# A change to a kernel

A Trainium2 kernel in raw Bass. Each change is traced through the code before it is run; then its result is given, and at the end why.

## The inputs

The reference program's inputs, by name, type and shape:

~~~text
x: float32 [2, 512, 128]
ctx_768: float32 [2, 154, 96]
mask_1x1xSxS2_bk0: bool [1, 1, 512, 154]
L0_xattn_ln_gamma: float32 [128]
L0_xattn_ln_beta: float32 [128]
L0_xattn_Wq: float32 [128, 1024]
L0_xattn_Wkv: float32 [96, 2048]
L0_xattn_Wo: float32 [1024, 128]
L0_xattn_bo: float32 [128]
L0_ffn_gate_w: float32 [8, 128]
L0_ffn_up_w: float32 [8, 128, 128]
L0_ffn_up_b: float32 [8, 128]
L0_ffn_down_w: float32 [8, 128, 128]
L0_ffn_down_b: float32 [8, 128]
L0_ffn_sh_up_w: float32 [128, 128]
L0_ffn_sh_up_b: float32 [128]
L0_ffn_sh_down_w: float32 [128, 128]
L0_ffn_sh_down_b: float32 [128]
L1_xattn_Wq: float32 [128, 512]
L1_xattn_Wk: float32 [96, 512]
L1_xattn_Wv: float32 [96, 512]
L1_xattn_Wo: float32 [512, 128]
L1_xattn_bo: float32 [128]
L1_ffn_Wq: float32 [128, 128]
L1_ffn_Wk: float32 [128, 128]
L1_ffn_Wv: float32 [128, 128]
L1_ffn_Wo: float32 [128, 128]
L1_ffn_g1: float32 [128]
L1_ffn_b1: float32 [128]
L1_ffn_g2: float32 [128]
L1_ffn_b2: float32 [128]
L1_ffn_Wg: float32 [128, 8]
L1_ffn_W1: float32 [8, 128, 64]
L1_ffn_W2: float32 [8, 64, 128]
~~~

## The kernel

This version passes the check below. Parts that the changes do not touch are left out, as marked.

~~~python
import struct
from contextlib import ExitStack
import concourse.bass as bass
from concourse import mybir
F32 = mybir.dt.float32
BF16 = mybir.dt.bfloat16
U32 = mybir.dt.uint32
ALU = mybir.AluOpType
ACT = mybir.ActivationFunctionType
AX = mybir.AxisListType
P = 128
EPS = 1e-5
MINUS_ONES = struct.unpack("<f", bytes([0x80, 0xBF] * 2))[0]
BLOCKED = -float(2.0 ** 100)
LARGEST = float(2.0 ** 127)
def build(nc, t, out):
    B, S, D = t["x"].shape
    _, T, C = t["ctx_768"].shape
    QT = S // P
    R = T - P
    STRIP = 32
    G4 = 4
    DH = 64
    H0 = t["L0_xattn_Wq"].shape[1] // DH
    H1 = t["L1_xattn_Wq"].shape[1] // DH
    E = t["L0_ffn_up_w"].shape[0]
    HS, DS = 16, 8
    XSCALE = float(DH) ** -0.5
    SSCALE = float(DS) ** -0.5
    EH = t["L1_ffn_W1"].shape[2]
    TP = P + STRIP
    assert (B, S, D, DH, QT) == (2, 512, 128, 64, 4) and R <= STRIP and HS * DS == D and 2 * EH == P
    assert C <= P
    ctx = ExitStack()
    with ctx:
        def sb(name, shape, dt=F32):
            return ctx.enter_context(nc.sbuf_tensor(name, shape, dt))
        def sem(name):
            return ctx.enter_context(nc.semaphore(name))
        class Room:
            def __init__(self, tensor):
                self.tensor, self.used = tensor, 0
            def take(self, n, dt=F32):
                v = self.tensor[:, self.used:self.used + n]
                self.used += n
                return v if dt is F32 else v.bitcast(dt)
        NPT = 16
        R1 = sb("R1", [P, 2 * (E + 1), S])
        PT = R1[:, 0:NPT, :]
        PSLOTS = 8
        prob = sb("prob", [P, PSLOTS, G4 * TP])
        turned = sb("turned", [P, 3, S])
        rests = sb("rests", [P, 2, S])
        late = prob[:, :, :].rearrange("p i k -> p (i k)")
        x = sb("x", [P, B, QT, D])
        OT = late[:, 0:2 * S].rearrange("p (c s) -> p c s", s=S)
# ... lines 57 to 71 left out
        ctxr = turned[0:STRIP, 2, B * C:2 * B * C].rearrange("p (b c) -> p b c", b=B)
        ctxT = sb("ctxT", [C, B, TP])
        masku = sb("masku", [P, QT, T], mybir.dt.uint8)
        maskb = sb("maskb", [P, QT, T])
        Wqk = sb("Wqk", [P, 2, D])
        allow = sb("allow", [P, QT, 2])
        class Layer:
            pass
        upw = sb("upw", [P, E + 1, P])
        dnw = sb("dnw", [P, E + 1, D])
        xa = []
        for n, H in enumerate((H0, H1)):
            a = Layer()
            a.n, a.H, a.G, a.C2 = n, H, H // G4, H // 2
            words = H * DH + H // 2 * D + H // 2 * B * T + B * a.G * (G4 + 1) * D
            if n == 0:
                words += H // 2 * B * TP
                words = max(words, (B + 3 + 2 + B * HS // 4 + B * HS // 4) * S + B * QT * HS * STRIP)
            a.words = words
            a.space = sb(f"space{n}", [P, words])
            m = Room(a.space)
            a.Wk = sb(f"Wk{n}", [P, H * DH])
            a.Wv = sb(f"Wv{n}", [P, H * DH])
            a.Wq = m.take(H * DH)
            a.Wo = m.take(H // 2 * D).rearrange("p (c d) -> p c d", d=D)
            a.KT = m.take(H // 2 * B * T).rearrange("p (c b k) -> p c b k", c=H // 2, b=B)
            a.VO = m.take(B * a.G * (G4 + 1) * D).rearrange("p (b g k d) -> p b g k d", b=B, g=a.G, d=D)
            if n == 0:
                VT = m.take(H // 2 * B * TP).rearrange("p (c b k) -> p c b k", c=H // 2, b=B)
            step = E + 1 if n == 0 else H // 2
            a.QT = [R1[:, step * b:step * b + H // 2, :] for b in range(B)]
            a.tiles = [(b, q, g) for b in range(B) for q in range(QT) for g in range(a.G)]
            a.t0 = B * QT * (H0 // G4) * n
            a.r0 = B * QT * n
            xa.append(a)
        tiles = [(a, t) for a in xa for t in range(len(a.tiles))]
        def hidden(n, b):
            if n == 0:
                return R1[:, (E + 1) * b:(E + 1) * (b + 1), :]
            return xa[1].space[:, E // 2 * S * b:E // 2 * S * (b + 1)].rearrange("p (c s) -> p c s", s=S)
        mx = sb("mx", [P, 2, QT, G4])
        nm = sb("nm", [P, 4, G4])
# ... lines 114 to 140 left out
        m = Room(xa[0].space)
        y = m.take(B * QT * D).rearrange("p (b q d) -> p b q d", b=B, q=QT)
        qk = [[m.take(S // 2, BF16) for _ in range(3)] for _ in range(2)]
        qkr = m.take(2 * S).rearrange("p (i s) -> p i s", i=2)
        stackq = [m.take(HS // 2 * S // 2, BF16).rearrange("p (c s) -> p c s", s=S) for _ in range(B)]
        stackk = [m.take(HS // 2 * S // 2, BF16).rearrange("p (c s) -> p c s", s=S) for _ in range(B)]
        TERMS = 6 * DS
        wide_v = QT * HS * STRIP
        m.used = xa[0].words - B * wide_v
        VS = [m.take(wide_v) for _ in range(B)]
        VS = [v.rearrange("p (q h d) -> p q h d", q=QT, h=HS) for v in VS]
        m = Room(late)
        m.used = 2 * S
        OS = m.take(2 * S).rearrange("p (i s) -> p i s", i=2)
        On = m.take(QT * HS * DS).rearrange("p (q h d) -> p q h d", q=QT, h=HS)
        zs = sb("zs", [P, 2, QT, G4])
        scratch = nc.dram_tensor("parts_scratch", [B, 2, 6, P, S], BF16).ap()
        pS = [ctx.enter_context(nc.psum_tensor(f"pS{i}", [P, 1024], F32)) for i in range(2)]
        pT = [ctx.enter_context(nc.psum_tensor(f"pT{i}", [P, 512], F32)) for i in range(2)]
        pC = [ctx.enter_context(nc.psum_tensor(f"pC{i}", [P, 512], F32)) for i in range(2)]
        BANK = {f"{r}{i}": b[i] for r, b in (("S", pS), ("T", pT), ("C", pC)) for i in range(2)}
        FULL = {n: sem(f"{n}_full") for n in BANK}
        FREE = {n: sem(f"{n}_free") for n in BANK}
        RING = {"S": ("S0", "S1"), "T": ("T0", "T1"), "C": ("C0", "C1"), "W": ("T0", "T1", "C1"), "A": ("C0",),
# ... lines 165 to 168 left out
        W = {k: sem(f"ld_{k}") for k in ("x0", "x1", "ctx", "rows", "first", "mask", "Wq0", "Wk0", "Wv0", "Wo0", "bo",
# ... lines 170 to 199 left out
        p_used = sem("p_used")
        stored = sem("stored")
        chain = {e: sem(f"{e}_chain") for e in ("dve", "act", "pool")}
        links = dict.fromkeys(chain, 0)
        block = ctx.enter_context(nc.Block())
        units = [(b, g) for b in range(B) for g in range(HS // G4)]
        PAIRS = [[(2, 1)] * QT] + [[(1, 1)] * QT] * 3 + [[(1, 1), (1, 1), (1, 0), (1, 0)], [(1, 1)] * QT,
                                                         [(1, 0), (1, 0), (0, 0), (0, 0)], [(0, 0)] * QT]
        PARKS = (3, 4)
        TERM_ROWS = (((0, slice(0, 3)), (1, slice(3, 5)), (2, slice(5, 6))),
                     ((0, slice(0, 4, 3)), (0, slice(5, 6)), (1, slice(1, 5, 3)), (2, slice(2, 3))))
        STACK_PARTS = ((0, slice(0, 2)), (0, slice(2, 8)), (1, slice(0, 4)), (1, slice(4, 8)))
        def filled(eng, key):
            bank, turn = at[key]
            eng.wait_ge(FULL[bank], turn + 1)
            return BANK[bank]
        def freed(key):
            return FREE[at[key][0]]
        def taken(eng, key):
            eng.wait_ge(freed(key), at[key][1] + 1)
        def link(eng, name, ins):
            links[name] += 1
            ins.then_inc(chain[name], 1)
            eng.wait_ge(chain[name], links[name])
        CHUNK = (0, P, 3 * P, 4 * P)
        PIECES = ((0, 0, 0, 0, slice(0, 128)), (1, 1, 1, 0, slice(32, 160)),
                  (0, 0, 1, 0, slice(128, 160)), (1, 0, 0, 0, slice(64, 160)),
                  (0, 1, 1, 32, slice(0, 32)), (1, 1, 0, 96, slice(0, 32)),
                  (0, 1, 1, 64, slice(32, 96)), (1, 0, 2, 64, slice(0, 64)),
                  (0, 1, 2, 0, slice(96, 160)))
        @block.tensor
        def _(pe):
            mm = nc.tensor.matmul
            tr = nc.tensor.transpose
            def claim(ring, key):
                bank = RING[ring][uses[ring] % len(RING[ring])]
                assert key not in at, key
                at[key] = (bank, turns[bank])
                if turns[bank]:
                    pe.wait_ge(FREE[bank], turns[bank])
                uses[ring] += 1
                turns[bank] += 1
                return BANK[bank]
            def warm(ring, count):
                bank = RING[ring][uses[ring] % len(RING[ring])]
                if turns[bank]:
                    pe.wait_ge(FREE[bank], turns[bank])
                for _ in range(count):
                    mm(BANK[bank][:, 0:S].rearrange("p (q k) -> p q k", q=QT), identb[:, :],
                       identb[:, :].unsqueeze(1).broadcast_to([P, QT, P]), start=True, stop=True)
            def full(key):
                return FULL[at[key][0]]
            def xt(stage, b, ring="C"):
                pe.wait_ge(xh_ready, stage * B + b + 1)
                ps = claim(ring, ("xT", stage, b))
                for q in range(QT):
                    last = tr(ps[:, q * P:(q + 1) * P], xh[:, b, q, :], ident[:, :])
                last.then_inc(full(("xT", stage, b)), 1)
            def context():
                pe.wait_ge(W["ctx"], 32)
                ps = claim("K", "ctxT")
                for b in range(B):
                    tr(ps[0:C, b * T:b * T + P], ctxm[:, b, :], ident[:, :])
                    last = tr(ps[0:C, b * T + P:(b + 1) * T], ctxr[0:R, b, :], ident[0:R, 0:R])
                last.then_inc(full("ctxT"), 1)
            def first_columns():
                pe.wait_ge(W["first"], 32)
                ps = claim("K", "cols0")
                tr(ps[:, 0:2], rows[0:2, :], ident[0:2, 0:2]).then_inc(full("cols0"), 1)
            def columns():
                pe.wait_ge(W["rows"], 16 * 6)
                ps = claim("T", "cols")
                tr(ps[:, 0:15], rows[0:15, :], ident[0:15, 0:15]).then_inc(full("cols"), 1)
                pe.wait_ge(W["gate"], 16)
                ps = claim("T", "gateT")
                tr(ps[:, 0:E], gwr[:, :], ident[0:E, 0:E]).then_inc(full("gateT"), 1)
            def context_rows(a, what, cs, ring):
# ... lines 277 to 282 left out
                if (what, n, cs[0]) == ("k", 0, 4):
                    pe.wait_ge(W["Wk0b"], 16)
                keys = T if what == "k" else TP
                for c in cs:
                    ps = claim(ring, (what + "T", n, c))
                    mm(ps[:, 0:B * keys].rearrange("p (b k) -> p b k", b=B), w[0:C, c * P:(c + 1) * P],
                       ctxT[:, :, 0:keys], start=True, stop=True).then_inc(full((what + "T", n, c)), 1)
            def folded_values(a, b, g):
                n = a.n
                if (b, g) == (0, 0):
                    pe.wait_ge(W[f"Wo{n}"], 16)
                for c in (2 * g, 2 * g + 1):
                    taken(pe, ("vT", n, c))
                ps = claim("S", ("vo", n, b, g))
                for i, j, k, o, keys in PIECES:
                    r, c = slice(DH * i, DH * (i + 1)), 2 * g + j
                    last = mm(ps[o:o + keys.stop - keys.start, 512 * i + D * k:512 * i + D * (k + 1)],
                              VT[r, c, b, keys], a.Wo[r, c, :], start=True, stop=True, skip_group_check=True)
                last.then_inc(full(("vo", n, b, g)), 1)
            def query(a, b, c, ring="T"):
                n = a.n
                if b == 0 and c == 0:
                    pe.wait_ge(W[f"Wq{n}"], 16)
                if (n, b, c) == (0, 0, 4):
                    pe.wait_ge(W["Wq0b"], 16)
                if c == 0:
                    taken(pe, ("xT", 2 * n, b))
                ps = claim(ring, ("q", n, b, c))
                mm(ps[:, :], a.Wq[:, c * P:(c + 1) * P], xT[:, b, :],
                   start=True, stop=True).then_inc(full(("q", n, b, c)), 1)
            def scores(a, t):
                n = a.n
# ... lines 315 to 321 left out
                for j in range(2):
                    for i in range(2):
                        r, c = slice(DH * i, DH * (i + 1)), 2 * g + j
                        last = mm(ps[:, 512 * i + T * j:512 * i + T * (j + 1)], a.QT[b][r, c, q * P:(q + 1) * P],
                                  a.KT[r, c, b, :], start=True, stop=True, skip_group_check=True)
                last.then_inc(full(("s", n, t)), 1)
            def turn(a, t):
                n, k = a.n, a.t0 + t
                pe.wait_ge(p_ready, k + 1)
                ps = claim("T", ("pt", n, t))
                for j in range(G4):
                    last = tr(ps[:, j * P:(j + 1) * P], prob[:, k % PSLOTS, CHUNK[j]:CHUNK[j] + P], ident[:, :])
                last.then_inc(full(("pt", n, t)), 1)
            def turn_rests(a, row):
                n = a.n
                ps = claim("T", ("pr", n, row))
                for g in range(a.G):
                    k = a.t0 + a.G * row + g
                    if n == 0 and row == 0 and g == 0:
                        pe.wait_ge(pads_ready, 1)
                    last = tr(ps[:, g * P:(g + 1) * P], prob[:, k % PSLOTS, 2 * P:3 * P], ident[:, :])
                last.then_inc(full(("pr", n, row)), 1)
            def values(a, t):
# ... lines 345 to 352 left out
                for j in range(G4):
                    last = mm(ps[:, 0:D], turned[:, k % 3, j * P:(j + 1) * P], a.VO[:, b, g, j, :],
                              start=(g == 0 and j == 0), stop=False, skip_group_check=True)
                last.then_inc(v_used, 1)
            def values_rests(a, row):
                n = a.n
                b = row // QT
                taken(pe, ("pr", n, row))
                ps = BANK[at[("o", n, row)][0]]
                for g in range(a.G):
                    last = mm(ps[:, 0:D], rests[:, (a.r0 + row) % 2, g * P:(g + 1) * P],
                              a.VO[:, b, g, G4, :], start=False, stop=(g == a.G - 1), skip_group_check=True)
                last.then_inc(full(("o", n, row)), 1)
            def step(a, t):
                if t + 2 < len(a.tiles):
                    scores(a, t + 2)
                turn(a, t)
                if t:
                    values(a, t - 1)
                    if t % a.G == 0:
                        values_rests(a, t // a.G - 1)
                if t % a.G == a.G - 1:
                    turn_rests(a, t // a.G)
            def last_step(a):
                values(a, len(a.tiles) - 1)
                values_rests(a, B * QT - 1)
# ... lines 379 to 436 left out
            def gate(n, b, ring="C"):
                taken(pe, ("xT", 1 + 3 * n, b))
                if n == 0:
                    taken(pe, "gateT")
                else:
                    pe.wait_ge(W["Wg"], 16)
                ps = claim(ring, ("gate", n, b))
                for q in range(QT):
                    last = mm(ps[:, q * E:(q + 1) * E], xT[:, b, q * P:(q + 1) * P],
                              gateT[:, :] if n == 0 else Wg[:, :], start=True, stop=True)
                last.then_inc(full(("gate", n, b)), 1)
            def up0(b, k):
                if k == 0:
                    pe.wait_ge(W["upw"], 32)
                ps = claim("S", ("up", 0, b, k))
                for i, e in enumerate(range(2 * k, min(2 * k + 2, E + 1))):
                    last = mm(ps[:, S * i:S * (i + 1)], upw[:, e, :], xT[:, b, :], start=True, stop=True)
                last.then_inc(full(("up", 0, b, k)), 1)
            def up1(b, e):
                if e == 0:
                    pe.wait_ge(W["W1"], 16)
                ps = claim("S", ("up", 1, b, e))
                for i in range(2):
                    w = W1[:, 4 * e + 2 * i:4 * e + 2 * i + 2, :].rearrange("p e h -> p (e h)")
                    last = mm(ps[:, S * i:S * (i + 1)], w, xT[:, b, :], start=True, stop=True)
                last.then_inc(full(("up", 1, b, e)), 1)
            def weight_rows(n, b, ring="C"):
                pe.wait_ge(cparts_ready, B * n + b + 1)
                ps = claim(ring, ("cT", n, b))
                for q in range(QT):
                    last = tr(ps[0:3 * E, q * 64:(q + 1) * 64].bitcast(BF16),
                              cparts[:, b, q, :, :].rearrange("p a e -> p (a e)"), identb[:, :])
                last.then_inc(full(("cT", n, b)), 1)
                if n == 0:
                    ps = claim("C", ("combT", b))
                    for q in range(QT):
                        last = tr(ps[0:E, q * P:(q + 1) * P], comb[:, b, q, :], ident[:, :])
                    last.then_inc(full(("combT", b)), 1)
# ... lines 475 to 580 left out
            def queries_keys(b):
                pe.wait_ge(W["Ws"], 64)
                pe.wait_ge(wqk_ready, 2)
                taken(pe, ("xT", 3, b))
                ps = claim("S", ("qk", b))
                for i in range(2):
                    last = mm(ps[:, S * i:S * (i + 1)], Wqk[:, i, :], xT[:, b, :], start=True, stop=True)
                last.then_inc(full(("qk", b)), 1)
            def value_rows(b):
                ps = claim("T", ("vs", b))
                for q in range(QT):
                    last = mm(ps[:, q * D:(q + 1) * D], xT[:, b, q * P:(q + 1) * P], Ws[:, 2, :],
                              start=True, stop=True)
                last.then_inc(full(("vs", b)), 1)
# ... lines 595 to 609 left out
            def self_attention():
                uu, G = units, HS // G4
                def values(u, kt, half):
                    b, g = uu[u]
                    pv, w = BANK[at[("spv", u)][0]], slice(S // 2 * half, S // 2 * (half + 1))
                    if not half:
                        taken(pe, ("sst", u, kt, G4 - 1))
                    for j in range(G4):
                        last = mm(pv[STRIP * j:STRIP * (j + 1), w], VS[b][:, kt, G4 * g + j, :],
                                  PT[:, 4 * kt + j, w], start=(kt == 0 and half == 0),
                                  stop=(kt == QT - 1 and half == 1), skip_group_check=True)
                    if half:
                        last.then_inc(full(("spv", u)) if kt == QT - 1 else p_used, 1)
                def maxima(u):
                    pe.wait_ge(mp_ready, u + 1)
                    ps = claim("W", ("smT", u))
                    for q in range(QT):
                        last = tr(ps[0:8, q * 64:(q + 1) * 64].bitcast(BF16),
                                  mparts[:, u % 2, q, :, :].rearrange("p a h -> p (a h)"), identb[:, :])
                    last.then_inc(full(("smT", u)), 1)
                def back(u):
                    taken(pe, ("spv", u))
                    ps = claim("S", ("sO", u))
                    for q in range(QT):
                        last = tr(ps[:, q * P:(q + 1) * P], OS[:, u % 2, q * P:(q + 1) * P], ident[:, :])
                    last.then_inc(full(("sO", u)), 1)
                def row_outT(b):
                    taken(pe, ("sO", b * G + G - 1))
                    ps = claim("W", ("onT", b))
                    for q in range(QT):
                        last = tr(ps[:, q * P:(q + 1) * P], On[:, q, :, :].rearrange("p h d -> p (h d)"), ident[:, :])
                    last.then_inc(full(("onT", b)), 1)
                def row_project(b):
                    taken(pe, ("onT", b))
                    ps = claim("S", ("sproj", b))
                    for q in range(QT):
                        last = mm(ps[:, q * D:(q + 1) * D], OT[:, b, q * P:(q + 1) * P], Ws[:, 3, :],
                                  start=True, stop=True)
                    last.then_inc(full(("sproj", b)), 1)
# ... lines 649 to 661 left out
                for u in range(len(uu)):
# ... lines 663 to 666 left out
                    for kt in range(QT):
                        for j in range(G4):
                            c, r = (G4 * g + j) // 2, slice(64 * (j % 2), 64 * (j % 2) + TERMS + 2)
                            ps = claim("W", ("sst", u, kt, j))
                            mm(ps[:, :], stackk[b][r, c, kt * P:(kt + 1) * P], stackq[b][r, c, :],
                               start=True, stop=True).then_inc(full(("sst", u, kt, j)), 1)
                            if j == 1:
                                for _ in range(PAIRS[u][kt][0]):
# ... lines 675 to 722 left out
        def _(act):
            A = nc.scalar
            cp = A.copy
            def xt(stage, b):
                ps = filled(act, ("xT", stage, b))
                if stage in (0, 3, 4):
                    c = {0: 0, 3: 2, 4: 4}[stage]
                    if (stage, b) == (0, 0):
                        taken(act, "cols0")
                    A.activation(xT[:, b, :], ps[:, :], ACT.Identity, bias=cols[:, c + 1:c + 2],
                                 scale=cols[:, c:c + 1]).then_inc(freed(("xT", stage, b)), 1)
                else:
                    cp(xT[:, b, :], ps[:, :]).then_inc(freed(("xT", stage, b)), 1)
            def context_rows(a, what, cs):
                for c in cs:
                    ps = filled(act, (what + "T", a.n, c))
                    if what == "k":
                        last = cp(a.KT[:, c, :, :].rearrange("p b k -> p (b k)"), ps[:, 0:B * T])
                    else:
                        last = cp(VT[:, c, :, :].rearrange("p b k -> p (b k)"), ps[:, 0:B * TP])
                    last.then_inc(freed((what + "T", a.n, c)), 1)
            def folded_values(a, b, g):
                ps = filled(act, ("vo", a.n, b, g))
                cp(a.VO[:, b, g, 0:G4, :].rearrange("p (i j) d -> p i j d", i=2),
                   ps[:, :].rearrange("p (i j d) -> p i j d", i=2, d=D)[:, :, 0:2, :])
                for i in range(2):
                    r = slice(DH * i, DH * (i + 1))
                    last = cp(a.VO[r, b, g, G4, :], ps[r, 512 * i + 2 * D:512 * i + 3 * D])
                last.then_inc(freed(("vo", a.n, b, g)), 1)
            def query(a, b, c):
                ps = filled(act, ("q", a.n, b, c))
                A.activation(a.QT[b][:, c, :], ps[:, :], ACT.Copy, scale=XSCALE).then_inc(freed(("q", a.n, b, c)), 1)
            def rounding(b, k):
                for i in range(2):
                    if k == 0:
                        src = filled(act, ("qk", b))[:, S * i:S * (i + 1)]
                        if b:
                            act.wait_ge(parked[i], 16 * PARKS[i])
                    else:
                        taken(act, ("qk", b))
                        src = qkr[:, i, :]
                    cp(qk[i][k], src).then_inc(rounded[i], 1)
            def value_rows(b):
                ps = filled(act, ("vs", b))
                act.wait_ge(vpads_ready, b + 1)
                cp(VS[b][:, :, :, 0:DS], ps[:, :].rearrange("p (q h d) -> p q h d", q=QT, h=HS))\
                    .then_inc(freed(("vs", b)), 1)
            def exponentials(a, t):
# ... lines 771 to 778 left out
                for j in range(G4):
                    p = prob[:, k % PSLOTS, j * TP:j * TP + T]
                    if n == 0:
                        last = A.activation(p, p, ACT.Exp, bias=nm[:, k % 4, j:j + 1], scale=-1.0,
# ... lines 783 to 788 left out
            def copy_turned(a, t):
                n, k = a.n, a.t0 + t
                ps = filled(act, ("pt", n, t))
                if k >= 3:
                    act.wait_ge(v_used, k - 2)
                cp(turned[:, k % 3, :], ps[:, :]).then_inc(freed(("pt", n, t)), 1)
            def step(a, t):
                copy_turned(a, t)
                if t + 2 < len(a.tiles):
                    exponentials(a, t + 2)
            def columns():
                ps = filled(act, "cols")
                cp(cols[:, 2:15], ps[:, 2:15]).then_inc(freed("cols"), 1)
                ps = filled(act, "gateT")
                cp(gateT[:, :], ps[:, 0:E]).then_inc(freed("gateT"), 1)
            def cross0():
                a = xa[0]
# ... lines 806 to 856 left out
            def gate(n, b):
                act.wait_ge(lg_ready, B * n + b + 1)
                A.activation(ex[:, b, :, :], ex[:, b, :, :], ACT.Exp).then_inc(ex_ready, 1)
            def up0(b, k):
                ps = filled(act, ("up", 0, b, k))
                if b == 0 and k == 0:
                    taken(act, "cols")
                for i, e in enumerate(range(2 * k, min(2 * k + 2, E + 1))):
                    last = A.activation(hidden(0, b)[:, e, :], ps[:, S * i:S * (i + 1)], ACT.Silu,
                                        bias=cols[:, 6 + e:7 + e])
                last.then_inc(freed(("up", 0, b, k)), 1)
            def up1(b, e):
                ps = filled(act, ("up", 1, b, e))
                A.activation(hidden(1, b)[:, 2 * e:2 * e + 2, :].rearrange("p e s -> p (e s)"), ps[:, :],
                             ACT.Relu).then_inc(freed(("up", 1, b, e)), 1)
            def weight_rows(n, b):
                ps = filled(act, ("cT", n, b))
                cp(cT[:, b, :], ps[0:3 * E, 0:256].bitcast(BF16)).then_inc(freed(("cT", n, b)), 1)
                if n == 0:
                    ps = filled(act, ("combT", b))
                    cp(combT[:, b, :], ps[0:E, :]).then_inc(freed(("combT", b)), 1)
            def ffn0():
                for k in range(2, E // 2 + 1):
# ... lines 880 to 891 left out
            def ffn1_first(u, kt):
                u -= len(units) - 2
                if (u, kt) == (0, 1):
                    xt(4, 0)
                if (u, kt) == (0, 3):
                    gate(1, 0)
                    up1(0, 0)
                if (u, kt) == (1, 0):
                    up1(0, 1)
                if (u, kt) == (1, 1):
                    weight_rows(1, 0)
            def ffn1_last():
                xt(4, 1)
                gate(1, 1)
                for e in range(2):
                    up1(1, e)
                weight_rows(1, 1)
            def self_attention():
                uu, G = units, HS // G4
                def maxima(u):
                    ps = filled(act, ("smT", u))
                    if u >= 2:
                        act.wait_ge(mrow_ready, 16 * 4 * (u - 1))
                    cp(mT[:, u % 2, :], ps[0:8, 0:256].bitcast(BF16)).then_inc(freed(("smT", u)), 1)
                def back(u):
                    ps = filled(act, ("spv", u))
                    cp(OS[:, u % 2, :], ps[:, :]).then_inc(freed(("spv", u)), 1)
                def row_outT(b):
                    ps = filled(act, ("onT", b))
                    cp(OT[:, b, :], ps[:, :]).then_inc(freed(("onT", b)), 1)
                maxima(0)
                xt(3, 1)
# ... lines 924 to 949 left out
            act.dma_start(ctxr[0:R, :, :], t["ctx_768"][:, P:T, :].rearrange("b k c -> k b c")).then_inc(W["ctx"], 16)
            half = H0 * DH // 2
            act.dma_start(xa[0].Wk[0:C, 0:half], t["L0_xattn_Wkv"][:, 0:half]).then_inc(W["Wk0"], 16)
            act.dma_start(xa[0].Wq[:, 0:half], t["L0_xattn_Wq"][:, 0:half]).then_inc(W["Wq0"], 16)
            act.dma_start(xa[0].Wk[0:C, half:2 * half], t["L0_xattn_Wkv"][:, half:2 * half]).then_inc(W["Wk0b"], 16)
            act.dma_start(xa[0].Wq[:, half:2 * half], t["L0_xattn_Wq"][:, half:2 * half]).then_inc(W["Wq0b"], 16)
            ps = filled(act, "ctxT")
            cp(ctxT[:, :, 0:T], ps[0:C, 0:B * T].rearrange("c (b k) -> c b k", b=B)).then_inc(freed("ctxT"), 1)
            context_rows(xa[0], "k", (0,))
            ps = filled(act, "cols0")
            cp(cols[:, 0:2], ps[:, 0:2]).then_inc(freed("cols0"), 1)
            xt(0, 0)
            context_rows(xa[0], "k", (2,))
# ... lines 963 to 968 left out
        def _(dve):
            V = nc.vector
            tt = V.tensor_tensor
            def seq(ins):
                link(dve, "dve", ins)
            def statistics(stage, b):
                src = y if stage == 4 else x
                if stage == 0:
                    dve.wait_ge(W[f"x{b}"], 16)
                for q in range(QT):
                    ins = V.bn_stats(stats[:, b, q, :], src[:, b, q, :])
                seq(ins)
                for q in range(QT):
                    ins = V.bn_aggr(mv[:, b, q, :], stats[:, b, q, :])
                ins.then_inc(stats_ready, 1)
            def normalise(stage, b):
                src = y if stage == 4 else x
                dve.wait_ge(rstd_ready, B * stage + b + 1)
                r = r2 if stage in (0, 3) else rstd
                for q in range(QT):
                    ins = V.tensor_scalar(xh[:, b, q, :], src[:, b, q, :], mv[:, b, q, 0:1], r[:, b, q:q + 1],
                                          ALU.subtract, ALU.mult)
                ins.then_inc(xh_ready, 1)
            def carried(b):
                dve.wait_ge(carry_ready, b + 1)
                for q in range(QT):
                    ins = V.tensor_scalar(y[:, b, q, :], x[:, b, q, :], mv[:, b, q, 0:1], rstd[:, b, q:q + 1],
                                          ALU.subtract, ALU.mult)
                ins.then_inc(y_ready, 1)
            def context_rows(a, what, cs):
                for c in cs:
                    ps = filled(dve, (what + "T", a.n, c))
                    if what == "k":
                        ins = V.tensor_copy(a.KT[:, c, :, :].rearrange("p b k -> p (b k)"), ps[:, 0:B * T])
                    else:
                        ins = V.tensor_copy(VT[:, c, :, :].rearrange("p b k -> p (b k)"), ps[:, 0:B * TP])
                    ins.then_inc(freed((what + "T", a.n, c)), 1)
            def folded_values(a, b, g):
                ps = filled(dve, ("vo", a.n, b, g))
                V.tensor_copy(a.VO[:, b, g, 0:G4, :].rearrange("p (i j) d -> p i j d", i=2),
                              ps[:, :].rearrange("p (i j d) -> p i j d", i=2, d=D)[:, :, 0:2, :])
                for i in range(2):
                    r = slice(DH * i, DH * (i + 1))
                    ins = V.tensor_copy(a.VO[r, b, g, G4, :], ps[r, 512 * i + 2 * D:512 * i + 3 * D])
                ins.then_inc(freed(("vo", a.n, b, g)), 1)
            def query(a, b, c):
                ps = filled(dve, ("q", a.n, b, c))
                V.tensor_scalar(a.QT[b][:, c, :], ps[:, :], XSCALE, None, ALU.mult)\
                    .then_inc(freed(("q", a.n, b, c)), 1)
            def remainders(b):
                ps = filled(dve, ("qk", b))
                for i in range(2):
                    dve.wait_ge(rounded[i], 2 * b + 1)
                    last = tt(qkr[:, i, :], ps[:, S * i:S * (i + 1)], qk[i][0], ALU.subtract)
                last.then_inc(freed(("qk", b)), 1)
            def third_parts(b):
                taken(dve, ("qk", b))
                for i in range(2):
                    dve.wait_ge(rounded[i], 2 * b + 2)
                    if b:
                        dve.wait_ge(parked[i], 16 * PARKS[i])
                    last = tt(qk[i][2], qkr[:, i, :], qk[i][1], ALU.subtract)
                    last.then_inc(thirds[i], 1)
            def masked(a, t):
                b, q, g = a.tiles[t]
                ps = filled(dve, ("s", 0, t))
                if t >= PSLOTS:
                    filled(dve, ("pr", 0, (t - PSLOTS) // a.G))
                if t == 0:
                    dve.wait_ge(mask_ready, 1)
                for j in range(G4):
                    c = 512 * (j // 2) + T * (j % 2)
                    last = V.tensor_tensor_reduce(prob[:, t % PSLOTS, j * TP:j * TP + T], ps[:, c:c + T], maskb[:, q, :],
                                                  -1.0, LARGEST, ALU.add, ALU.min, nm[:, t % 4, j:j + 1])
                last.then_inc(freed(("s", 0, t)), 1)
            def maxima(a, t):
                n, k = a.n, a.t0 + t
                if n == 0:
                    masked(a, t)
                    return
                ps = filled(dve, ("s", n, t))
                V.tensor_reduce(nm[:, k % 4, :], ps[:, :].rearrange("p (i k) -> p i k", i=2)[:, :, 0:2 * T].rearrange(
                    "p i (j k) -> p i j k", j=2), AX.X, ALU.max, negate=True).then_inc(nm_ready, 1)
            def divide(a, t):
                n, k = a.n, a.t0 + t
                if n == 0:
                    dve.wait_ge(e_ready, t + 1)
                else:
                    taken(dve, ("s", n, t))
                seq(V.reciprocal(rz[:, k % 4, :], z[:, k % 4, :]))
                o = prob[:, k % PSLOTS, :].rearrange("p (j k) -> p j k", j=G4)[:, :, 0:T]
                tt(o, o, rz[:, k % 4, :].unsqueeze(2).broadcast_to([P, G4, T]), ALU.mult).then_inc(p_ready, 1)
            def copy_rests(a, row):
                n = a.n
                ps = filled(dve, ("pr", n, row))
                V.tensor_copy(rests[:, (a.r0 + row) % 2, 0:a.G * P], ps[:, 0:a.G * P])\
                    .then_inc(freed(("pr", n, row)), 1)
            def row_sum(a, row):
                n, b, q = a.n, row // QT, row % QT
                if q == 0:
                    dve.wait_ge(xb_ready, B * 2 * n + b + 1)
                ps = filled(dve, ("o", n, row))
                tt(x[:, b, q, :], ps[:, 0:D], x[:, b, q, :], ALU.add).then_inc(freed(("o", n, row)), 1)
                taken(dve, ("o", n, row))
                seq(V.bn_stats(stats[:, b, q, :], x[:, b, q, :]))
                ins = V.bn_aggr(mv[:, b, q, :], stats[:, b, q, :])
                if q == QT - 1:
                    ins.then_inc(stats_ready, 1)
            def step(a, t):
                if t + 2 < len(a.tiles):
                    maxima(a, t + 2)
                if t + 1 < len(a.tiles):
                    divide(a, t + 1)
                if t and t % a.G == 0:
                    row_sum(a, t // a.G - 1)
                if t % a.G == a.G - 1:
                    copy_rests(a, t // a.G)
# ... lines 1086 to 1147 left out
            def logits(n, b):
                l = lg[:, b, :, :]
                ps = filled(dve, ("gate", n, b))
                V.tensor_copy(l.rearrange("p q e -> p (q e)"), ps[:, 0:QT * E]).then_inc(freed(("gate", n, b)), 1)
                taken(dve, ("gate", n, b))
                seq(V.tensor_reduce(g1[:, b, :, 0], l, AX.X, ALU.max))
                tt(ex[:, b, :, :], l, g1[:, b, :, 0:1].broadcast_to([P, QT, E]), ALU.subtract).then_inc(lg_ready, 1)
# ... lines 1155 to 1190 left out
            def weights(n, b, e):
                ps = filled(dve, ("cb", n, b, e))
                if e == 0:
                    ups = E // 2 + 1 if n == 0 else 2
                    taken(dve, ("up", n, b, ups - 1))
                    taken(dve, ("up", n, b, ups - 2))
                h = hidden(n, b)[:, e, :] if n == 0 else \
                    hidden(n, b)[:, 2 * e:2 * e + 2, :].rearrange("p e s -> p (e s)")
                tt(h, h, ps[:, :], ALU.mult).then_inc(freed(("cb", n, b, e)), 1)
            def downs(n, b):
                dve.wait_ge(xb_ready, B * (1 + 2 * n) + b + 1)
                ps = filled(dve, ("dn", n, b))
                row = x[:, b, :, :].rearrange("p q d -> p (q d)")
                tt(row, row, ps[:, 0:S], ALU.add).then_inc(freed(("dn", n, b)), 1)
# ... lines 1205 to 1227 left out
            def ffn1_first(u, kt):
                u -= len(units) - 2
                if (u, kt) == (0, 2):
                    logits(1, 0)
                if (u, kt) == (0, 3):
                    gate(1, 0)
                if u == 1 and kt >= 2:
                    weights(1, 0, kt - 2)
            def ffn1_last():
                logits(1, 1)
                gate(1, 1)
                for e in range(2):
                    weights(1, 1, e)
                downs(1, 1)
            pairs = iter([(u, k) for u in range(len(units)) for k in range(8)])
            def pair_maxima(count):
                for _ in range(count):
                    u, k = next(pairs, (None, None))
                    if u is None:
                        return
                    ps = filled(dve, ("ss", u, k))
                    j = 2 * (k % 2)
                    V.tensor_reduce(mx[:, u % 2, k // 2, j:j + 2], ps[:, :].rearrange("p (i k) -> p i k", i=2),
                                    AX.X, ALU.max).then_inc(freed(("ss", u, k)), 1)
            def self_attention():
                uu, G = units, HS // G4
                def back(u):
                    b, g = uu[u]
                    ps = filled(dve, ("sO", u))
                    v = ps[:, 0:S].rearrange("p (q j d) -> p q j d", q=QT, j=G4)
                    z = zs[:, u % 2, :, :]
                    seq(V.reciprocal(z, v[:, :, :, DS]))
                    tt(On[:, :, G4 * g:G4 * (g + 1), :], v[:, :, :, 0:DS],
                       z.unsqueeze(3).broadcast_to([P, QT, G4, DS]), ALU.mult).then_inc(freed(("sO", u)), 1)
                def row_project(b):
                    ps = filled(dve, ("sproj", b))
                    row = y[:, b, :, :].rearrange("p q d -> p (q d)")
                    tt(row, ps[:, 0:S], row, ALU.add).then_inc(freed(("sproj", b)), 1)
                    taken(dve, ("sproj", b))
                    statistics(4, b)
# ... lines 1268 to 1307 left out
        def _(pool):
            G = nc.gpsimd
            def seq(ins):
                link(pool, "pool", ins)
            for m in (ident, identb):
                seq(G.memset(m[:, :], 0.0))
# ... lines 1314 to 1319 left out
            def norm(stage, b):
                pool.wait_ge(stats_ready, B * stage + b + 1)
                half = mhalf[:, 0:QT]
                if stage in (0, 3):
                    seq(G.tensor_scalar(v2[:, b, :], mv[:, b, :, 1], EPS, EPS, ALU.add, ALU.mult))
                    seq(G.tensor_tensor(v2[:, b, :], v2[:, b, :], mv[:, b, :, 1], ALU.add))
                    G.tensor_tensor(r2[:, b, :], v2[:, b, :], half, ALU.pow).then_inc(rstd_ready, 1)
                    pool.wait_ge(rstd_ready, B * stage + b + 1)
                if stage:
                    seq(G.tensor_scalar(ve[:, b, :], mv[:, b, :, 1], EPS, None, ALU.add))
                    G.tensor_tensor(rstd[:, b, :], ve[:, b, :], half, ALU.pow)\
                        .then_inc(carry_ready if stage == 3 else rstd_ready, 1)
            def add_bias(stage, b):
                pool.wait_ge(xh_ready, B * stage + b + 1)
                if stage == 0 and b == 0:
                    pool.wait_ge(W["bo"], 48)
                o = x[:, b, :, :]
                if stage == 0:
                    pool.wait_ge(allow_ready, 1)
                    seq(G.tensor_tensor(o, o, allow[:, :, 1].unsqueeze(2).broadcast_to([P, QT, D]), ALU.add))
                G.tensor_tensor(o, o, bo[:, stage, :].unsqueeze(1).broadcast_to([P, QT, D]), ALU.add)\
                    .then_inc(xb_ready, 1)
            def expert_selections():
                for c in range(H0 // 2 - 4, H0 // 2):
                    taken(pool, ("kT", 0, c))
                seq(G.memset(selc[:, :, :], 0.0))
                for part in range(3):
                    seq(G.affine_select(out=selc[:, :, :], in_=selc[:, :, :], compare_op=ALU.not_equal, fill=1.0,
                                        base=-E * part, pattern=[[-1, E], [0, P]], channel_multiplier=1))
                seq(G.iota(iotai[:, :], pattern=[[1, E]], base=0, channel_multiplier=0))
                G.tensor_copy(iota[:, :], iotai[:, :]).then_inc(consts, 1)
                pool.wait_ge(consts, 1)
            seq(G.memset(ctxT[:, :, T:TP], 0.0))
            norm(0, 0)
            G.memset(prob[:, :, :].rearrange("p i (j k) -> p i j k", j=G4)[:, :, :, T:TP], 0.0).then_inc(pads_ready, 1)
            add_bias(0, 0)
            norm(0, 1)
            pool.wait_ge(rstd_ready, B)
            add_bias(0, 1)
            pool.wait_ge(xb_ready, B)
            expert_selections()
            pool.wait_ge(W["Ws"], 64)
            for i in range(2):
                G.tensor_copy(Wqk[:, i, :].rearrange("p (d par c) -> p c par d", d=DS, par=2),
                              Ws[:, i, :].rearrange("p (c par d) -> p c par d", par=2, d=DS)).then_inc(wqk_ready, 1)
                pool.wait_ge(wqk_ready, i + 1)
# ... lines 1366 to 1380 left out
            for b in range(B):
                r = slice(32, 64)
                seq(G.memset(stackk[b][r, :, :].bitcast(F32), MINUS_ONES))
                r = slice(96, 128)
                G.memset(stackk[b][r, :, :].bitcast(F32), MINUS_ONES).then_inc(kpads_ready, 1)
                pool.wait_ge(kpads_ready, b + 1)
            def parts(u):
                taken(pool, ("ss", u, 7))
                m, r = mx[:, u % 2, :, :], mr[:, u % 2, :, :]
                hi, lo = (mparts[:, u % 2, :, a, :] for a in range(2))
                seq(G.tensor_copy(hi, m))
                seq(G.tensor_tensor(r, m, hi, ALU.subtract))
                G.tensor_copy(lo, r).then_inc(mp_ready, 1)
# ... lines 1394 to 1408 left out
        def _(sp):
            def load(dst, src, name):
                sp.dma_start(dst, src).then_inc(W[name], 16)
            def row(v):
                return v.rearrange("(a d) -> a d", a=1)
            load(x[:, 0, :, :], t["x"][0].rearrange("(q p) d -> p q d", p=P), "x0")
            for i, k in enumerate(("L0_xattn_ln_gamma", "L0_xattn_ln_beta")):
                load(rows[i:i + 1, :], row(t[k]), "first")
            load(masku[:, :, :], t["mask_1x1xSxS2_bk0"][0, 0].rearrange("(q p) k -> p q k", p=P), "mask")
            load(xa[0].Wv[0:C, :], t["L0_xattn_Wkv"][:, H0 * DH:2 * H0 * DH], "Wv0")
            load(xa[0].Wo[:, :, :], t["L0_xattn_Wo"].rearrange("(c p) d -> p c d", p=P), "Wo0")
            load(bo[:, 0, :], t["L0_xattn_bo"].partition_broadcast(P), "bo")
            load(x[:, 1, :, :], t["x"][1].rearrange("(q p) d -> p q d", p=P), "x1")
# ... lines 1422 to 1435 left out
            load(dnb[:, :], t["L0_ffn_down_b"], "dnw")
            load(xa[1].Wo[:, :, :], t["L1_xattn_Wo"].rearrange("(c p) d -> p c d", p=P), "Wo1")
            for i, k in enumerate(("Wq", "Wk", "Wv", "Wo")):
                load(Ws[:, i, :], t[f"L1_ffn_{k}"], "Ws")
            load(Wg[:, :], t["L1_ffn_Wg"], "Wg")
            load(W1[:, :, :], t["L1_ffn_W1"].rearrange("e d h -> d e h"), "W1")
            load(W2[:, :, :], t["L1_ffn_W2"].rearrange("(c i) h d -> (i h) c d", i=2), "W2")
            def park(b):
                for i in range(2):
                    for j, to in TERM_ROWS[i]:
                        sp.wait_ge(rounded[i] if j < 2 else thirds[i], (2 * b + j if j < 2 else b) + 1)
                        dst = scratch[b, i, to].rearrange("r p s -> p r s")
                        src = qk[i][j].unsqueeze(1).broadcast_to([P, dst.shape[1], S])
                        sp.dma_start(dst, src).then_inc(parked[i], 16)
            def load_stacks(k):
                b, cs = STACK_PARTS[k]
                for i in range(2):
                    sp.wait_ge(parked[i], 16 * PARKS[i] * (b + 1))
                    if i == 1:
                        sp.wait_ge(kpads_ready, b + 1)
                    for par in range(2):
                        src = scratch[b, i].rearrange("r (d e c) s -> e (r d) c s", d=DS, e=2)[par]
                        rows_ = slice(64 * par, 64 * par + TERMS)
                        dst = (stackq, stackk)[i][b][rows_, cs, :]
                        sp.dma_start(dst, src[:, cs, :]).then_inc(stacked[k], 16)
            def fill_maxima(u):
                b, g = units[u]
                taken(sp, ("smT", u))
                for part in range(2):
                    for pair in range(2):
                        m0 = G4 * part + 2 * pair
                        sp.dma_start(stackq[b][48 + part:P:64, 2 * g + pair, :], mT[m0:m0 + 2, u % 2, :])\
                            .then_inc(mrow_ready, 16)
# ... lines 1469 to 1483 left out
_INS = ["x", "ctx_768", "mask_1x1xSxS2_bk0", "L0_xattn_ln_gamma", "L0_xattn_ln_beta", "L0_xattn_Wq",
# ... lines 1485 to 1489 left out
def kernel(**inputs):
# ... lines 1491 to 1496 left out
    for name in _INS:
        a = _np.ascontiguousarray(inputs[name])
        arrays[f"in_{name}_dram"] = a
        aps[name] = nc.dram_tensor(f"in_{name}_dram", a.shape, _mybir.dt.from_np(a.dtype),
                                   kind="ExternalInput").ap()
    shape = inputs["x"].shape
    out = nc.dram_tensor("out_0_dram", shape, _mybir.dt.float32, kind="ExternalOutput").ap()
# ... lines 1504 to 1507 left out
~~~

## The check

Each version is built for the chip and then run in the instruction-level simulator with its race detector on. The run must end, and the outputs must be finite and agree with the reference within bounds. A version can fail by a data race, a semaphore race, a deadlock, NaN or inf, wrong values, a read of memory that it has not written, or a refusal by the build. The simulator fills memory that was never written with NaN and refuses most reads of bytes that still belong to an earlier tile.

## Change 1, to the kernel above

~~~diff
--- before.py
+++ after.py
@@ -29,6 +29,7 @@
     SSCALE = float(DS) ** -0.5
     EH = t["L1_ffn_W1"].shape[2]
     TP = P + STRIP
+    VG = 2 * B * TP + 64
     assert (B, S, D, DH, QT) == (2, 512, 128, 64, 4) and R <= STRIP and HS * DS == D and 2 * EH == P
     assert C <= P
     ctx = ExitStack()
@@ -85,7 +86,7 @@
             a.n, a.H, a.G, a.C2 = n, H, H // G4, H // 2
             words = H * DH + H // 2 * D + H // 2 * B * T + B * a.G * (G4 + 1) * D
             if n == 0:
-                words += H // 2 * B * TP
+                words += H // 4 * VG + 64
                 words = max(words, (B + 3 + 2 + B * HS // 4 + B * HS // 4) * S + B * QT * HS * STRIP)
             a.words = words
             a.space = sb(f"space{n}", [P, words])
@@ -97,7 +98,8 @@
             a.KT = m.take(H // 2 * B * T).rearrange("p (c b k) -> p c b k", c=H // 2, b=B)
             a.VO = m.take(B * a.G * (G4 + 1) * D).rearrange("p (b g k d) -> p b g k d", b=B, g=a.G, d=D)
             if n == 0:
-                VT = m.take(H // 2 * B * TP).rearrange("p (c b k) -> p c b k", c=H // 2, b=B)
+                VT = m.take(H // 4 * VG + 64)
+                VTG = VT[:, 64:].rearrange("p (g w) -> p g w", w=VG)
             step = E + 1 if n == 0 else H // 2
             a.QT = [R1[:, step * b:step * b + H // 2, :] for b in range(B)]
             a.tiles = [(b, q, g) for b in range(B) for q in range(QT) for g in range(a.G)]
@@ -209,6 +211,8 @@
         TERM_ROWS = (((0, slice(0, 3)), (1, slice(3, 5)), (2, slice(5, 6))),
                      ((0, slice(0, 4, 3)), (0, slice(5, 6)), (1, slice(1, 5, 3)), (2, slice(2, 3))))
         STACK_PARTS = ((0, slice(0, 2)), (0, slice(2, 8)), (1, slice(0, 4)), (1, slice(4, 8)))
+        def value_store(c):
+            return VTG[:, c // 2, 0:2 * B * TP].rearrange("p (b j k) -> p b j k", b=B, j=2)[:, :, c % 2, :]
         def filled(eng, key):
             bank, turn = at[key]
             eng.wait_ge(FULL[bank], turn + 1)
@@ -222,11 +226,9 @@
             ins.then_inc(chain[name], 1)
             eng.wait_ge(chain[name], links[name])
         CHUNK = (0, P, 3 * P, 4 * P)
-        PIECES = ((0, 0, 0, 0, slice(0, 128)), (1, 1, 1, 0, slice(32, 160)),
-                  (0, 0, 1, 0, slice(128, 160)), (1, 0, 0, 0, slice(64, 160)),
-                  (0, 1, 1, 32, slice(0, 32)), (1, 1, 0, 96, slice(0, 32)),
-                  (0, 1, 1, 64, slice(32, 96)), (1, 0, 2, 64, slice(0, 64)),
-                  (0, 1, 2, 0, slice(96, 160)))
+        PIECES = ((0, 0, 0, 0), (1, 0, 0, 64), (0, 1, 1, -32), (1, 1, 1, 32),
+                  (0, 0, 2, 128), (1, 1, 2, -96), (0, 1, 3, 96), (1, 0, 3, -64))
+        FIXES = ((0, 3, slice(0, 64), G4), (1, 3, slice(64, P), G4), (0, 2, slice(0, 32), 1), (1, 2, slice(96, P), 2))
         @block.tensor
         def _(pe):
             mm = nc.tensor.matmul
@@ -294,10 +296,11 @@
                 for c in (2 * g, 2 * g + 1):
                     taken(pe, ("vT", n, c))
                 ps = claim("S", ("vo", n, b, g))
-                for i, j, k, o, keys in PIECES:
+                for i, j, k, first in PIECES:
                     r, c = slice(DH * i, DH * (i + 1)), 2 * g + j
-                    last = mm(ps[o:o + keys.stop - keys.start, 512 * i + D * k:512 * i + D * (k + 1)],
-                              VT[r, c, b, keys], a.Wo[r, c, :], start=True, stop=True, skip_group_check=True)
+                    o = 64 + VG * g + TP * (2 * b + j) + first
+                    last = mm(ps[:, 512 * i + D * k:512 * i + D * (k + 1)], VT[r, o:o + P], a.Wo[r, c, :],
+                              start=True, stop=True, skip_group_check=True)
                 last.then_inc(full(("vo", n, b, g)), 1)
             def query(a, b, c, ring="T"):
                 n = a.n
@@ -739,15 +742,14 @@
                     if what == "k":
                         last = cp(a.KT[:, c, :, :].rearrange("p b k -> p (b k)"), ps[:, 0:B * T])
                     else:
-                        last = cp(VT[:, c, :, :].rearrange("p b k -> p (b k)"), ps[:, 0:B * TP])
+                        last = cp(value_store(c), ps[:, 0:B * TP].rearrange("p (b k) -> p b k", b=B))
                     last.then_inc(freed((what + "T", a.n, c)), 1)
             def folded_values(a, b, g):
                 ps = filled(act, ("vo", a.n, b, g))
                 cp(a.VO[:, b, g, 0:G4, :].rearrange("p (i j) d -> p i j d", i=2),
                    ps[:, :].rearrange("p (i j d) -> p i j d", i=2, d=D)[:, :, 0:2, :])
-                for i in range(2):
-                    r = slice(DH * i, DH * (i + 1))
-                    last = cp(a.VO[r, b, g, G4, :], ps[r, 512 * i + 2 * D:512 * i + 3 * D])
+                for i, k, r, to in FIXES:
+                    last = cp(a.VO[r, b, g, to, :], ps[r, 512 * i + D * k:512 * i + D * (k + 1)])
                 last.then_inc(freed(("vo", a.n, b, g)), 1)
             def query(a, b, c):
                 ps = filled(act, ("q", a.n, b, c))
@@ -1001,15 +1003,14 @@
                     if what == "k":
                         ins = V.tensor_copy(a.KT[:, c, :, :].rearrange("p b k -> p (b k)"), ps[:, 0:B * T])
                     else:
-                        ins = V.tensor_copy(VT[:, c, :, :].rearrange("p b k -> p (b k)"), ps[:, 0:B * TP])
+                        ins = V.tensor_copy(value_store(c), ps[:, 0:B * TP].rearrange("p (b k) -> p b k", b=B))
                     ins.then_inc(freed((what + "T", a.n, c)), 1)
             def folded_values(a, b, g):
                 ps = filled(dve, ("vo", a.n, b, g))
                 V.tensor_copy(a.VO[:, b, g, 0:G4, :].rearrange("p (i j) d -> p i j d", i=2),
                               ps[:, :].rearrange("p (i j d) -> p i j d", i=2, d=D)[:, :, 0:2, :])
-                for i in range(2):
-                    r = slice(DH * i, DH * (i + 1))
-                    ins = V.tensor_copy(a.VO[r, b, g, G4, :], ps[r, 512 * i + 2 * D:512 * i + 3 * D])
+                for i, k, r, to in FIXES:
+                    ins = V.tensor_copy(a.VO[r, b, g, to, :], ps[r, 512 * i + D * k:512 * i + D * (k + 1)])
                 ins.then_inc(freed(("vo", a.n, b, g)), 1)
             def query(a, b, c):
                 ps = filled(dve, ("q", a.n, b, c))
@@ -1350,6 +1351,8 @@
                 G.tensor_copy(iota[:, :], iotai[:, :]).then_inc(consts, 1)
                 pool.wait_ge(consts, 1)
             seq(G.memset(ctxT[:, :, T:TP], 0.0))
+            seq(G.memset(VT[:, 0:64], 0.0))
+            seq(G.memset(VTG[:, :, 2 * B * TP:], 0.0))
             norm(0, 0)
             G.memset(prob[:, :, :].rearrange("p i (j k) -> p i j k", j=G4)[:, :, :, T:TP], 0.0).then_inc(pads_ready, 1)
             add_bias(0, 0)
~~~

### Trace

1. The diff, hunk by hunk.
- `VG = 2*B*TP + 64`; with TP = 160 this is 704.
- `words` for layer 0 grows from `H//2*B*TP` (160H) to `H//4*VG + 64` (176H + 64): SBUF `space0`.
- `VT` becomes flat, with 64 lead words; `VTG` views G groups of 704.
- `value_store(c)`: destination of the vT evacuation, ordered (b, j, k) per group.
- `PIECES`: eight full-partition matmuls; `FIXES`: four partial copies.
- PE `folded_values`: 128-column windows of `VT`, output into `pS` column blocks k = 0..3 of bank i.
- ACT `context_rows` writes `value_store(c)`; ACT `folded_values` copies `FIXES` after the bulk copy.
- DVE `context_rows` and `folded_values`: the same two edits.
- Pool: two memsets of the pads of `VT`.

2. Layout. Block (g, b, j) starts at 64 + 704g + 160(2b + j), and `value_store` gives offset b·320 + j·160 within the group. These match `o` before `first` is added. Pads lie at 0..63 and at 640..703 of each group.

3. Bounds of each window `VT[r, o:o+P]`, relative to the group start.
- b=0, piece (1,0,3,-64): -64..63. For g=0 this is the lead pad, `VT[0:64]`; for g>0 it is the tail pad of group g-1.
- b=0, piece (1,1,2,-96): 160-96 = 64..191.
- b=1, piece (0,1,3,96): 480+96 = 576..703, ending on the last pad word.
- b=1, piece (0,0,2,128): 448..575.
- b=0, piece (0,1,3,96): 256..383, reaching into block (b=1, j=0) of chunk 2g.
- b=1, piece (1,0,3,-64): 256..383, reaching into chunk 2g+1 of b=0.

Every window stays in `VT`. Each word read is either a pad or belongs to chunks 2g and 2g+1, which `taken(pe, ("vT", n, c))` awaits for both batches, since one copy writes both b.

4. Values, against the old `PIECES`. Old (i, j, k, o, keys) placed key `keys.start` on partition o.
- i=0, k=0: j=0, keys 0..127. New (0,0,0,0) is identical.
- i=0, k=1, old: partitions 0..31 from j=0 keys 128..159, and 32..127 from j=1 keys 0..95. New (0,1,1,-32) puts j=1 key p-32 on partition p≥32. Its partitions 0..31 hold j=0 keys 128..159 but multiplied by `Wo[r, 2g+1]`, the wrong chunk. `FIXES` (0, 2, 0:32, 1) overwrites them from piece (0,0,2,128), which uses `Wo` chunk 2g. The bulk view puts (i, j) at slot 2i + j, so slot 1 is right.
- i=1, k=0, old: partitions 0..95 from j=0 keys 64..159, and 96..127 from j=1 keys 0..31. New (1,0,0,64) gives the first part. Piece (1,1,2,-96) gives j=1 key p-96, copied by (1, 2, 96:128, 2) into slot 2.
- i=1, k=1: j=1, keys 32..159, new (1,1,1,32).
- Slot G4, old: partitions 0..63 from i=0, j=1, keys 96..159; 64..127 from i=1, j=0, keys 0..63. New pieces (0,1,3,96) and (1,0,3,-64) with the first two `FIXES` reproduce both.

The arithmetic is preserved provided the fix copies land after the bulk copy.

5. PSUM. Column 512i + 128k with k ≤ 3 ends at 511 in each bank. Each matmul has `start=True, stop=True` and nothing accumulates, so clearing the bits of a bank harms nothing. Rows 0..63 (i=0) write bank 0 and rows 64..127 (i=1) write bank 1, so two row tiles never share a bank. All eight blocks are written on 128 partitions, and the copies read only written words. Fix operands start at partitions 0, 64 and 96 with equal source and destination ranges, and are fp32 PSUM reads on ACT and DVE, both legal.

6. New overlap in the evacuation. The bulk copy writes `a.VO[:, b, g, 0:G4, :]` on all partitions. The third fix writes `a.VO[0:32, b, g, 1, :]` and the fourth `a.VO[96:128, b, g, 2, :]`, both inside that range. The old trailing copies wrote only slot `G4`, disjoint from the bulk copy, so this write-after-write is new. Is there an order between the two writes? In both engines' code the bulk instruction carries no `then_inc`, and no `seq`, `link` or `wait_ge` stands between it and the `FIXES` loop. The kernel links same-engine dependent pairs explicitly elsewhere, as in `seq(V.reciprocal(...))`. The Trainium skill, "PSUM — Partial Sum Buffer", states that the ScalarE and VectorE queues are strict FIFO, which orders dispatch. "VectorE: DVE Perf Modes" warns that the drain is no data-visibility fence and measures stale reads after writes; it also notes that one intervening op removed that effect, and two fix copies intervene here. For a write after a write the Trainium skill does not say. On the chip the later write probably lands last, but no semaphore joins the two writes, and this holds at every call, from (n=0, b=0, g=0) on.

7. The pad memsets. `seq(G.memset(VT[:, 0:64], 0.0))` and `seq(G.memset(VTG[:, :, 640:], 0.0))` complete before `norm(0, 0)` starts on Pool. The path to PE: `rstd_ready` from `norm(0,0)`; `dve.wait_ge(rstd_ready, 1)` in `normalise`; `xh_ready`; `pe.wait_ge(xh_ready, ...)` in `xt(0, 0)`. A PE `folded_values` issued after `xt(0,0)` sees the zeros. The PE call order is left out. The pads are disjoint from `value_store`, so the memsets do not meet the ACT or DVE copies. The pool `links` counter advances by two, and it is counted automatically.

8. Layer 1 reuse. `VT` lives in `space0` and `folded_values` uses it for n=1 too, with G from H1. `y`, `qk`, the stacks and `VS` alias `space0` and may overwrite the pads. If layer 1's values are folded after that, the pad words feed only discarded partitions: 64..127 of piece (0,1,3,96) and 0..63 of (1,0,3,-64). When layer 1's values are folded is decided in `ffn0`, which is left out. The `VT` start offset is unchanged; its groups shift by 64 plus 64 per group.

9. Space. Growth is 16·H0 + 64 words, under 1.3 KiB for H0 ≤ 16. It vanishes if the `max` term of (2+3+2+8+8)·512 + 4096 = 15872 words dominates. The total cannot be formed from the printed lines. `m.used = xa[0].words - B*wide_v` moves `VS` with `words`, still inside the tensor.

10. Weighing. Bounds, values, PSUM banks and written bytes close in steps 3 to 5. The pad ordering closes through `rstd_ready` and `xh_ready`, subject to the unseen call order, and space is a minor build risk. The fault present on every schedule is step 6: the bulk copy and the third fix write the same `a.VO` bytes on one engine with no semaphore between them, first at the evacuation of ("vo", 0, 0, 0). If queue order counts as ordering for two writes on one engine, the version passes. The forecast is a data race on `a.VO` slot 1, partitions 0..31.

Verdict before the run: it fails with a data race (chance of passing: 42 in 100).

### Result

The version failed with a data race.

~~~text
RaceCondition: Single-core race (core 0)
WRITE(space0) without proper synchronization with prior op WRITE(space0) which is DVE instruction #39, but this WRITE is only synchronized with DVE instructions through #36.
Prior Instruction I-3665 : DVE TensorCopy wait:S[S0_full]>=2 out=[dt.float32@space0_set+4512:[[15872, 128], [1, 512]]] in=[dt.float32@pS0_set:[[1024, 128], [512, 2], [1, 256]]] 
Current Instruction I-3668 : DVE TensorCopy out=[dt.float32@space0_set+4640:[[15872, 32], [1, 128]]] in=[dt.float32@pS0_set+256:[[1024, 32], [1, 128]]] 
~~~

## Trying a fix

Step 6 found it: prior I-3665 is the bulk copy at +4512, current I-3668 the third fix at +4640, slot 1 on 32 partitions, and synchronization reaches only DVE #36, not #39. The bulk copy must complete first. ACT has the same overlap; linking both keeps the eight windows.

~~~diff
--- before.py
+++ after.py
@@ -747,6 +747,6 @@
             def folded_values(a, b, g):
                 ps = filled(act, ("vo", a.n, b, g))
-                cp(a.VO[:, b, g, 0:G4, :].rearrange("p (i j) d -> p i j d", i=2),
-                   ps[:, :].rearrange("p (i j d) -> p i j d", i=2, d=D)[:, :, 0:2, :])
+                link(act, "act", cp(a.VO[:, b, g, 0:G4, :].rearrange("p (i j) d -> p i j d", i=2),
+                                    ps[:, :].rearrange("p (i j d) -> p i j d", i=2, d=D)[:, :, 0:2, :]))
                 for i, k, r, to in FIXES:
                     last = cp(a.VO[r, b, g, to, :], ps[r, 512 * i + D * k:512 * i + D * (k + 1)])
@@ -1008,6 +1008,6 @@
             def folded_values(a, b, g):
                 ps = filled(dve, ("vo", a.n, b, g))
-                V.tensor_copy(a.VO[:, b, g, 0:G4, :].rearrange("p (i j) d -> p i j d", i=2),
-                              ps[:, :].rearrange("p (i j d) -> p i j d", i=2, d=D)[:, :, 0:2, :])
+                seq(V.tensor_copy(a.VO[:, b, g, 0:G4, :].rearrange("p (i j) d -> p i j d", i=2),
+                                  ps[:, :].rearrange("p (i j d) -> p i j d", i=2, d=D)[:, :, 0:2, :]))
                 for i, k, r, to in FIXES:
                     ins = V.tensor_copy(a.VO[r, b, g, to, :], ps[r, 512 * i + D * k:512 * i + D * (k + 1)])
~~~

Each bulk copy now increments its engine's chain, and the engine waits for that count before any fix, so slots 1 and 2 are rewritten in order. The last fix still frees the bank. link keeps both counts, and a wait on an earlier instruction of the same engine cannot deadlock. The space total is unchanged. The remaining risk is the widened VT: its pads rest on the left-out order of PE and Pool calls, where a second race could show. Chance of passing: 83 in 100.

The patched version passed the check.

The run confirms that the linked copies satisfy the race detector, and no second fault shows, nor one from the left-out PE and Pool order that the forecast feared; the patched version was not run on a chip. The patch cures the fault by a completion order. The wait also stands before the two slot `G4` fixes, which needed none. The ACT hunk was not tested alone, so its need is not proven.

## Why change 1 failed

The rule that decides the case comes from the message: for the race detector, queue order on DVE does not order two writes to the same bytes. In the passing kernel the trailing copies wrote only slot `G4`, which the bulk copy never touches.

Harm on a chip is not shown. The Trainium skill, "VectorE: DVE Perf Modes", measures stale same-engine reads after writes. By its model of held instructions, a Vector instruction whose operands start in another quadrant than the previous ones starts only when every earlier Vector instruction has finished. The second fix (partition 64 after 0) and the third (0 after 64) are such instructions, so on DVE the bulk copy would be finished first. The model is one of Vector instructions and does not reach the ACT pair.

The trace in hindsight. Step 6 decided it by naming the bulk copy and the third fix on slot 1. The doubt in step 10 is settled for the checker: queue order does not count for these two writes. The row size 15872 settles step 9: the `max` term dominates, so `space0` did not grow. Steps 7 and 8 rested on the left-out PE call order; the patched version keeps those pads and memsets, and the simulator accepted them. Step 6's "probably lands last" was a guess, and no run tests it. Step 10's "first at the evacuation of ("vo", 0, 0, 0)" fits the report: `a.VO` begins at word `H0 * (P + T)`, and with T from 128 to 160 and H0 a multiple of 4, only H0 = 16, T = 154, b = 0 and g = 0 put a bulk copy at +4512. Step 6 looked for a rule on a write after a write and missed that the model of held instructions bears on the DVE pair.

To carry over. When a raw Bass change can make a later write overlap an earlier one, as a full write followed by partial overwrites does, compare the destination ranges. Wherever two overlap, two matmuls on PE from the same row tile apart, look for a wait or an explicit drain before the second write that passes only once the first has completed, even on one engine.
